# Attention edge phase (L3): stage lags on TensorE and VectorE re-cut, value transposes split off, numerator and denominator scans reordered

A Trainium2 kernel in raw Bass, reviewed for correctness before it was run.

## The reference

~~~python
import numpy as np
import jax
import jax.numpy as jnp
def _softmax(x, axis=-1):
    return jax.nn.softmax(x, axis=axis)
def _gelu(x):
    return jax.nn.gelu(x, approximate=True)
def _silu(x):
    return jax.nn.silu(x)
def _sigmoid(x):
    return jax.nn.sigmoid(x)
def _layernorm(x, axis=-1, eps=1e-05):
    m = jnp.mean(x, axis=axis, keepdims=True)
    v = jnp.var(x, axis=axis, keepdims=True)
    return (x - m) / jnp.sqrt(v + eps)
def _scatter_add(tgt, idx, src, axis=0):
    return tgt.at[idx].add(src)
def _segment_sum(src, seg, n):
    return jax.ops.segment_sum(src, seg, n)
kernel_name = 'mk_gnn_resnorm_d4_gnn_r8_596971'
def setup_inputs(seed: int=0):
    np.random.seed(seed)
    _w = jnp.asarray
    def _rec_inputs():
        import jax
        import jax.numpy as jnp
        _gk = jax.random.key(seed)
        x = -0.000202 + 1 * jax.random.normal(jax.random.fold_in(_gk, 1), (6250, 128), jnp.float32)
        _s = jax.random.randint(jax.random.fold_in(_gk, 2), (50000,), 0, 6250, jnp.int32)
        _d = jax.random.randint(jax.random.fold_in(_gk, 3), (50000,), 0, 6250, jnp.int32)
        _loop = jnp.arange(6250, dtype=jnp.int32)
        src = jnp.concatenate([_s, _d, _loop])
        dst = jnp.concatenate([_d, _s, _loop])
        _o = jnp.argsort(dst, stable=True)
        src = src[_o]
        dst = dst[_o]
        edge_weight = jax.random.uniform(jax.random.fold_in(_gk, 13), (106250,), jnp.float32, 0.0, 1)
        return (x, src, dst, edge_weight)
    x, src, dst, edge_weight = _rec_inputs()
    def _L0_gnn_setup():
        import jax, jax.numpy as jnp
        import numpy as np
        N_NODES = 6250
        N_EDGES = 100000
        D_IN = 128
        D_OUT = 128
        key = jax.random.key(seed)
        k1, k2, k3 = jax.random.split(key, 3)
        x = jax.random.normal(k1, (N_NODES, D_IN), dtype=jnp.float32)
        edge_index = jax.random.randint(k2, (2, N_EDGES), 0, N_NODES, dtype=jnp.int64)
        weight = jax.random.normal(k3, (2 * D_IN, D_OUT), dtype=jnp.float32) * (6.0 / (2 * D_IN + D_OUT)) ** 0.5
        return {'x': x, 'edge_index': edge_index, 'weight': weight}
    _L0_gnn_all = _L0_gnn_setup()
    _L0_gnn_in = {k: v for k, v in _L0_gnn_all.items() if k in ('weight',)}
    del _L0_gnn_all
    def _L1_gnn_setup():
        import jax, jax.numpy as jnp
        import numpy as np
        N = 12500
        E = 100000
        D = 128
        key = jax.random.key(seed)
        ks = jax.random.split(key, 12)
        s = lambda fan_in: 1.0 / np.sqrt(fan_in)
        return {'h': jax.random.normal(ks[0], (N, D), dtype=jnp.float32), 'w': jax.random.uniform(ks[1], (E,), dtype=jnp.float32), 'src': jax.random.randint(ks[2], (E,), 0, N, dtype=jnp.int32), 'dst': jax.random.randint(ks[3], (E,), 0, N, dtype=jnp.int32), 'W1': jax.random.uniform(ks[4], (2 * D + 1, D), jnp.float32, -s(2 * D + 1), s(2 * D + 1)), 'b1': jnp.zeros((D,), jnp.float32), 'W2': jax.random.uniform(ks[5], (D, D), jnp.float32, -s(D), s(D)), 'b2': jnp.zeros((D,), jnp.float32), 'U1': jax.random.uniform(ks[6], (2 * D, D), jnp.float32, -s(2 * D), s(2 * D)), 'c1': jnp.zeros((D,), jnp.float32), 'U2': jax.random.uniform(ks[7], (D, D), jnp.float32, -s(D), s(D)), 'c2': jnp.zeros((D,), jnp.float32)}
    _L1_gnn_all = _L1_gnn_setup()
    _L1_gnn_in = {k: v for k, v in _L1_gnn_all.items() if k in ('W1', 'b1', 'W2', 'b2', 'U1', 'c1', 'U2', 'c2')}
    del _L1_gnn_all
    def _L2_gnn_setup():
        import jax, jax.numpy as jnp
        import numpy as np
        N_NODES = 6250
        N_EDGES = 100000
        IN_CH = 128
        OUT_CH = 128
        MLP_HID = 64
        key = jax.random.key(seed)
        ks = jax.random.split(key, 8)
        x = jax.random.normal(ks[0], (N_NODES, IN_CH), dtype=jnp.float32)
        edge_index = jax.random.randint(ks[1], (2, N_EDGES), 0, N_NODES, dtype=jnp.int64)
        s1 = 1.0 / np.sqrt(2 * IN_CH)
        mlp_w1 = jax.random.uniform(ks[2], (2 * IN_CH, MLP_HID), jnp.float32, -s1, s1)
        mlp_b1 = jax.random.uniform(ks[3], (MLP_HID,), jnp.float32, -s1, s1)
        s2 = 1.0 / np.sqrt(MLP_HID)
        mlp_w2 = jax.random.uniform(ks[4], (MLP_HID, 1), jnp.float32, -s2, s2)
        mlp_b2 = jax.random.uniform(ks[5], (1,), jnp.float32, -s2, s2)
        s3 = 1.0 / np.sqrt(IN_CH)
        conv_w = jax.random.uniform(ks[6], (IN_CH, OUT_CH), jnp.float32, -s3, s3)
        conv_b = jnp.zeros((OUT_CH,), jnp.float32)
        return {'x': x, 'edge_index': edge_index, 'mlp_w1': mlp_w1, 'mlp_b1': mlp_b1, 'mlp_w2': mlp_w2, 'mlp_b2': mlp_b2, 'conv_w': conv_w, 'conv_b': conv_b}
    _L2_gnn_all = _L2_gnn_setup()
    _L2_gnn_in = {k: v for k, v in _L2_gnn_all.items() if k in ('mlp_w1', 'mlp_b1', 'mlp_w2', 'mlp_b2', 'conv_w', 'conv_b')}
    del _L2_gnn_all
    def _L3_gnn_setup():
        import jax, jax.numpy as jnp
        import numpy as np
        N = 6250
        E = 100000
        IN_DIM = 128
        HEADS = 4
        OUT_C = 32
        HC = HEADS * OUT_C
        key = jax.random.key(seed)
        ks = jax.random.split(key, 12)
        x = jax.random.normal(ks[0], (N, IN_DIM), dtype=jnp.float32)
        edge_index = jax.random.randint(ks[1], (2, E), 0, N, dtype=jnp.int64)
        s = 1.0 / np.sqrt(IN_DIM)
        Wq = jax.random.normal(ks[2], (IN_DIM, HC), dtype=jnp.float32) * s
        bq = jnp.zeros((HC,), dtype=jnp.float32)
        Wk = jax.random.normal(ks[3], (IN_DIM, HC), dtype=jnp.float32) * s
        bk = jnp.zeros((HC,), dtype=jnp.float32)
        Wv = jax.random.normal(ks[4], (IN_DIM, HC), dtype=jnp.float32) * s
        bv = jnp.zeros((HC,), dtype=jnp.float32)
        Wskip = jax.random.normal(ks[5], (IN_DIM, HC), dtype=jnp.float32) * s
        bskip = jnp.zeros((HC,), dtype=jnp.float32)
        Wbeta = jax.random.normal(ks[6], (3 * HC, 1), dtype=jnp.float32) * (1.0 / np.sqrt(3 * HC))
        return {'x': x, 'edge_index': edge_index, 'Wq': Wq, 'bq': bq, 'Wk': Wk, 'bk': bk, 'Wv': Wv, 'bv': bv, 'Wskip': Wskip, 'bskip': bskip, 'Wbeta': Wbeta}
    _L3_gnn_all = _L3_gnn_setup()
    _L3_gnn_in = {k: v for k, v in _L3_gnn_all.items() if k in ('Wq', 'bq', 'Wk', 'bk', 'Wv', 'bv', 'Wskip', 'bskip', 'Wbeta')}
    del _L3_gnn_all
    return {'x': x, 'src': src, 'dst': dst, 'edge_weight': edge_weight, 'L0_gnn_weight': _L0_gnn_in['weight'], 'L1_gnn_W1': _L1_gnn_in['W1'], 'L1_gnn_b1': _L1_gnn_in['b1'], 'L1_gnn_W2': _L1_gnn_in['W2'], 'L1_gnn_b2': _L1_gnn_in['b2'], 'L1_gnn_U1': _L1_gnn_in['U1'], 'L1_gnn_c1': _L1_gnn_in['c1'], 'L1_gnn_U2': _L1_gnn_in['U2'], 'L1_gnn_c2': _L1_gnn_in['c2'], 'L2_gnn_mlp_w1': _L2_gnn_in['mlp_w1'], 'L2_gnn_mlp_b1': _L2_gnn_in['mlp_b1'], 'L2_gnn_mlp_w2': _L2_gnn_in['mlp_w2'], 'L2_gnn_mlp_b2': _L2_gnn_in['mlp_b2'], 'L2_gnn_conv_w': _L2_gnn_in['conv_w'], 'L2_gnn_conv_b': _L2_gnn_in['conv_b'], 'L3_gnn_Wq': _L3_gnn_in['Wq'], 'L3_gnn_bq': _L3_gnn_in['bq'], 'L3_gnn_Wk': _L3_gnn_in['Wk'], 'L3_gnn_bk': _L3_gnn_in['bk'], 'L3_gnn_Wv': _L3_gnn_in['Wv'], 'L3_gnn_bv': _L3_gnn_in['bv'], 'L3_gnn_Wskip': _L3_gnn_in['Wskip'], 'L3_gnn_bskip': _L3_gnn_in['bskip'], 'L3_gnn_Wbeta': _L3_gnn_in['Wbeta']}
def reference(x, src, dst, edge_weight, L0_gnn_weight, L1_gnn_W1, L1_gnn_b1, L1_gnn_W2, L1_gnn_b2, L1_gnn_U1, L1_gnn_c1, L1_gnn_U2, L1_gnn_c2, L2_gnn_mlp_w1, L2_gnn_mlp_b1, L2_gnn_mlp_w2, L2_gnn_mlp_b2, L2_gnn_conv_w, L2_gnn_conv_b, L3_gnn_Wq, L3_gnn_bq, L3_gnn_Wk, L3_gnn_bk, L3_gnn_Wv, L3_gnn_bv, L3_gnn_Wskip, L3_gnn_bskip, L3_gnn_Wbeta):
    import jax
    import jax.numpy as jnp
    def _L0_gnn_ref(x, edge_index, weight):
        import jax, jax.numpy as jnp
        import numpy as np
        N_NODES = 6250
        N_EDGES = 100000
        D_IN = 128
        D_OUT = 128
        src = edge_index[0]
        dst = edge_index[1]
        n = x.shape[0]
        msgs = x[src]
        agg_sum = jax.ops.segment_sum(msgs, dst, num_segments=n)
        counts = jax.ops.segment_sum(jnp.ones((src.shape[0],), dtype=x.dtype), dst, num_segments=n)
        agg_mean = agg_sum / jnp.maximum(counts, 1.0)[:, None]
        h = jnp.concatenate([x, agg_mean], axis=-1)
        return h @ weight
    def _L1_gnn_ref(h, w, src, dst, W1, b1, W2, b2, U1, c1, U2, c2):
        import jax, jax.numpy as jnp
        import numpy as np
        N = 12500
        E = 100000
        D = 128
        n = h.shape[0]
        msg_in = jnp.concatenate([h[src], h[dst], w[:, None]], axis=1)
        msg = jax.nn.relu(msg_in @ W1 + b1) @ W2 + b2
        agg = jax.ops.segment_max(msg, dst, num_segments=n)
        deg = jax.ops.segment_sum(jnp.ones((dst.shape[0],), jnp.int32), dst, num_segments=n)
        agg = jnp.where((deg > 0)[:, None], agg, jnp.zeros((), h.dtype))
        upd_in = jnp.concatenate([h, agg], axis=1)
        return jax.nn.relu(upd_in @ U1 + c1) @ U2 + c2
    def _L2_gnn_ref(x, edge_index, mlp_w1, mlp_b1, mlp_w2, mlp_b2, conv_w, conv_b):
        import jax, jax.numpy as jnp
        import numpy as np
        N_NODES = 6250
        N_EDGES = 100000
        IN_CH = 128
        OUT_CH = 128
        MLP_HID = 64
        n = x.shape[0]
        row, col = (edge_index[0], edge_index[1])
        edge_feat = jnp.concatenate([x[row], x[col]], axis=-1)
        h = jax.nn.gelu(edge_feat @ mlp_w1 + mlp_b1, approximate=False)
        edge_weight = jax.nn.sigmoid(h @ mlp_w2 + mlp_b2)[:, 0]
        loop = jnp.arange(n, dtype=row.dtype)
        row_f = jnp.concatenate([row, loop])
        col_f = jnp.concatenate([col, loop])
        ew_f = jnp.concatenate([edge_weight, jnp.ones((n,), x.dtype)])
        deg = jax.ops.segment_sum(ew_f, col_f, num_segments=n)
        dinv = jnp.where(deg > 0, jax.lax.rsqrt(deg), 0.0)
        norm = dinv[row_f] * ew_f * dinv[col_f]
        xt = x @ conv_w
        msg = xt[row_f] * norm[:, None]
        out = jax.ops.segment_sum(msg, col_f, num_segments=n)
        return out + conv_b
    def _L3_gnn_ref(x, edge_index, Wq, bq, Wk, bk, Wv, bv, Wskip, bskip, Wbeta):
        import jax, jax.numpy as jnp
        import numpy as np
        N = 6250
        E = 100000
        IN_DIM = 128
        HEADS = 4
        OUT_C = 32
        HC = HEADS * OUT_C
        n = x.shape[0]
        src = edge_index[0]
        dst = edge_index[1]
        q = (x @ Wq + bq).reshape(n, HEADS, OUT_C)
        k = (x @ Wk + bk).reshape(n, HEADS, OUT_C)
        v = (x @ Wv + bv).reshape(n, HEADS, OUT_C)
        score = jnp.einsum('ehc,ehc->eh', q[dst], k[src]) / jnp.sqrt(jnp.asarray(OUT_C, dtype=x.dtype))
        m = jax.ops.segment_max(score, dst, num_segments=n)
        m = jnp.where(jnp.isfinite(m), m, 0.0)
        p = jnp.exp(score - m[dst])
        denom = jax.ops.segment_sum(p, dst, num_segments=n)
        alpha = p / jnp.maximum(denom[dst], 1e-16)
        msg = v[src] * alpha[:, :, None]
        out = jax.ops.segment_sum(msg, dst, num_segments=n)
        out = out.reshape(n, HC)
        x_r = x @ Wskip + bskip
        beta = jax.nn.sigmoid(jnp.concatenate([out, x_r, out - x_r], axis=-1) @ Wbeta)
        return beta * x_r + (1.0 - beta) * out
    edge_index = jnp.stack([src, dst])
    x = _layernorm(x + _L0_gnn_ref(x, edge_index, L0_gnn_weight), axis=-1)
    x = _layernorm(x + _L1_gnn_ref(x, edge_weight, src, dst, L1_gnn_W1, L1_gnn_b1, L1_gnn_W2, L1_gnn_b2, L1_gnn_U1, L1_gnn_c1, L1_gnn_U2, L1_gnn_c2), axis=-1)
    x = _layernorm(x + _L2_gnn_ref(x, edge_index, L2_gnn_mlp_w1, L2_gnn_mlp_b1, L2_gnn_mlp_w2, L2_gnn_mlp_b2, L2_gnn_conv_w, L2_gnn_conv_b), axis=-1)
    x = _layernorm(x + _L3_gnn_ref(x, edge_index, L3_gnn_Wq, L3_gnn_bq, L3_gnn_Wk, L3_gnn_bk, L3_gnn_Wv, L3_gnn_bv, L3_gnn_Wskip, L3_gnn_bskip, L3_gnn_Wbeta), axis=-1)
    return x
_drawn_inputs = setup_inputs
def setup_inputs(seed=0):
    import zlib
    import numpy as np
    out = dict(_drawn_inputs(seed))
    spreads = {'L1_gnn_b1': (0.0, 0.8),
     'L1_gnn_b2': (0.0, 0.36),
     'L1_gnn_c1': (0.0, 0.1),
     'L1_gnn_c2': (0.0, 0.1),
     'L2_gnn_conv_b': (0.0, 0.1),
     'L3_gnn_bq': (0.0, 0.705),
     'L3_gnn_bk': (0.0, 2.0),
     'L3_gnn_bv': (0.0, 0.1),
     'L3_gnn_bskip': (0.0, 0.1)}
    factors = {'edge_weight': 200.0, 'L2_gnn_mlp_w1': 5.279, 'L2_gnn_mlp_b1': 8.0, 'L2_gnn_mlp_w2': 4.758}
    for name, (base, spread) in spreads.items():
        noise = np.random.default_rng([zlib.crc32(name.encode()), seed]).standard_normal(out[name].shape)
        drawn = base * np.exp(spread * noise) if base else spread * noise
        out[name] = jnp.asarray(drawn.astype(out[name].dtype))
    for name, factor in factors.items():
        out[name] = (out[name] * factor).astype(out[name].dtype)
    return out
~~~

## The kernel before

This version passed the check below.

Parts that the change does not touch are left out, as marked.

~~~python
from contextlib import ExitStack
import numpy as np
import concourse.bass as bass
from concourse import mybir
F32 = mybir.dt.float32
I32 = mybir.dt.int32
BF16 = mybir.dt.bfloat16
ALU = mybir.AluOpType
ACT = mybir.ActivationFunctionType
AX = mybir.AxisListType.X
P = 128
N, E, D = 6250, 106250, 128
HID = 64
HEADS, HEAD = 4, 32
BT = 4
BE = BT * P
SLOTS = 4
TILES = -(-E // (P * BT * SLOTS)) * BT * SLOTS
BATCHES = TILES // BT
EP = TILES * P
NT = -(-N // (P * BT)) * BT
NP = NT * P
NB = NT // BT
NSLOTS = 3
FAR = -3.0e38
EPS = 1e-5
# ... lines 27 to 59 left out
class Phase:
# ... lines 61 to 64 left out
    def sb(self, name, shape, dtype=F32):
        return self.ctx.enter_context(self.nc.sbuf_tensor(f"{self.name}_{name}", shape, dtype))
    def ps(self, name, shape=(P, BE), dtype=F32):
        return self.ctx.enter_context(self.nc.psum_tensor(f"{self.name}_{name}", list(shape), dtype))
    def sem(self, name):
        s = self.nc.alloc_semaphore(name=f"{self.name}_{name}")
# ... lines 71 to 94 left out
def build(nc, d, out):
    with ExitStack() as ctx:
        def sb(name, shape, dtype=F32):
            return ctx.enter_context(nc.sbuf_tensor(name, shape, dtype))
        def dram(name, shape, dtype=F32):
            return nc.dram_tensor(name, shape, dtype, kind="Internal").ap()
# ... lines 101 to 122 left out
        g["w"], g["row"], g["wide"] = weights, rowsb, wide
        g["same"] = dram("same", [EP], BF16)
        g["fresh"] = dram("fresh", [EP], BF16)
        g["ends"] = dram("ends", [EP], BF16)
# ... lines 127 to 148 left out
def setup(nc, d, g):
# ... lines 150 to 175 left out
    with Phase(nc, "set") as ph:
# ... lines 177 to 199 left out
        def _(sp):
# ... lines 201 to 209 left out
            sp.wait_ge(s_mask, 1)
            sp.dma_start(chunk(g["same"]), g["same_c"][:, :]).then_inc(s_w, 16)
            sp.wait_ge(s_mask, 2)
            sp.dma_start(chunk(g["fresh"]), far[0][:, :]).then_inc(s_w, 16)
# ... lines 214 to 233 left out
        def _(pe):
            pe.wait_ge(s_id, 2)
            def turn(n, k, r):
                landed(pe, s_xs, k, r)
                room(pe, s_tc, n, NSLOTS)
                for t in range(BT):
                    m = pe.transpose(pT[k][:, cols(t)], xs[k][:, t, :], g["ident"][:, :])
                m.then_inc(s_tp, 1)
            pipeline(pe, NB, NSLOTS, [(0, turn)])
        @block.gpsimd
        def _(gp):
# ... lines 245 to 318 left out
def gatherer(gp, table, gath, idx, s_gath, s_idx, s_go, s_free):
    def gather(n, k, r):
# ... lines 321 to 323 left out
        for t in range(BT):
            gp.indirect_dma_start(out=gath[k][:, t, :], out_offset=None, in_=table,
                                  in_offset=bass.IndirectOffsetOnAxis(ap=idx[k][:, t:t + 1], axis=0)).then_inc(s_gath[k], 16)
    pipeline(gp, BATCHES, SLOTS, [(0, gather)])
def indexer(v, g, idx, s_idx, s_gath):
    for k in range(SLOTS):
        v.tensor_copy(idx[k][:, :], g["src"][:, k * BT:(k + 1) * BT]).then_inc(s_idx, 1)
    def ahead(n, k, r):
        landed(v, s_gath, k, r, BT)
        v.tensor_copy(idx[k][:, :], g["src"][:, bass.ds((n + SLOTS) * BT, BT)]).then_inc(s_idx, 1)
    return ahead
def start_of(acc, n, k):
    return 0.0 if isinstance(n, int) and n == 0 else acc[(k - 1) % len(acc)][:, BE - 1:BE]
def edges_sum(nc, g, name, table, ew):
    with Phase(nc, name) as ph:
# ... lines 339 to 344 left out
        pB = [ph.ps(f"pB{k}") for k in range(2)]
        s_turn, s_scan, s_ret, s_back, s_scale = (ph.sem(n) for n in ("turn", "scan", "ret", "back", "scale"))
        s_mask, s_out = ph.slot_sems("mask", SLOTS), ph.slot_sems("out", SLOTS)
        run = g["run"].rearrange("(p t) f -> p t f", p=P)
# ... lines 349 to 351 left out
        def _(sp):
            def load(n, k, r):
                room(sp, s_scan, n, SLOTS)
                sp.dma_start(mask[k][:, :], g["same"][bass.ds(n * BE, BE)].unsqueeze(0).to_broadcast([P, BE])).then_inc(s_mask[k], 16)
            pipeline(sp, BATCHES, SLOTS, [(0, load)])
        @block.gpsimd
        def _(gp):
            gatherer(gp, table, gath, idx, s_gath, s_idx, s_go, s_free)
        @block.tensor
        def _(pe):
            def turn(n, k, r):
                if ew is None:
                    landed(pe, s_gath, k, r, BT)
# ... lines 365 to 370 left out
                m.then_inc(s_turn, 1)
            def ret(n, k, r):
                need(pe, s_scan, n)
                room(pe, s_back, n, 2)
                for t in range(BT):
                    m = pe.transpose(pB[k % 2][:, cols(t)], acc[k][:, cols(t)], g["ident"][:, :])
                m.then_inc(s_ret, 1)
            pipeline(pe, BATCHES, SLOTS, [(0, turn), (1, ret)])
        @block.vector
        def _(v):
            def scan(n, k, r):
                need(v, s_turn, n)
                landed(v, s_mask, k, r)
                room(v, s_ret, n, SLOTS)
                room(v, s_scan, n, 1)
                v.tensor_tensor_scan(acc[k][:, :], mask[k][:, :], pT[k % 2][:, :], start_of(acc, n, k),
                                     ALU.mult, ALU.add).then_inc(s_scan, 1)
            pipeline(v, BATCHES, SLOTS, [(0, scan), (0, indexer(v, g, idx, s_idx, s_gath))])
        @block.scalar
        def _(act):
# ... lines 391 to 396 left out
            def store(n, k, r):
                need(act, s_ret, n)
                stored(act, s_out, k, r)
                act.activation(rows(back[k][:, :, :]), pB[k % 2][:, :], ACT.Copy).then_inc(s_back, 1)
                need(act, s_back, n)
                act.dma_start(run[:, bass.ds(n * BT, BT), :], back[k][:, :, :]).then_inc(s_out[k], 16)
            pipeline(act, BATCHES, SLOTS, ([] if ew is None else [(0, scale)]) + [(2, store)])
            for k in range(SLOTS):
                act.wait_ge(s_out[k], 16 * BATCHES // SLOTS)
def mask_load(sp, table, mask, s_mask, s_free):
    def load(n, k, r):
        room(sp, s_free, n, SLOTS)
        sp.dma_start(mask[k][:, :], table[bass.ds(n * BE, BE)].unsqueeze(0).to_broadcast([P, BE])).then_inc(s_mask[k], 16)
    return load
def edges_max(nc, d, g):
    w = g["w"]
    with Phase(nc, "L1") as ph:
        gath, idx, s_gath, s_idx, s_go = edge_buffers(ph, D)
        slot = lambda name, width=BE, dtype=F32: [ph.sb(f"{name}{k}", [P, width], dtype) for k in range(SLOTS)]
        weight = ph.sb("weight", [P, TILES])
        same, fresh = slot("same", BE, BF16), slot("fresh", BE, BF16)
        seed, sent, dest, pre, hid, acc, back = (slot(n) for n in ("seed", "sent", "dest", "pre", "hid", "acc", "back"))
        pA = [ph.ps(f"pA{k}") for k in range(2)]
        pS = [ph.ps(f"pS{k}") for k in range(2)]
        pM = [ph.ps(f"pM{k}") for k in range(2)]
        pB = [ph.ps(f"pB{k}") for k in range(2)]
        s_wt, s_sent, s_turn, s_turns, s_dest, s_pre, s_hid, s_msg, s_max, s_ret, s_back = (ph.sem(n) for n in
            ("wt", "sent", "turn", "turns", "dest", "pre", "hid", "msg", "max", "ret", "back"))
        s_same, s_fresh, s_seed, s_out = (ph.slot_sems(n, SLOTS) for n in ("same", "fresh", "seed", "out"))
        run = g["run"].rearrange("(p t) f -> p t f", p=P)
        seeds = g["seed"].rearrange("(p t) f -> p t f", p=P)
        block = ph.block()
        @block.sync
        def _(sp):
            sp.dma_start(weight[:, :], d["weight"]).then_inc(s_wt, 16)
            def load_seed(n, k, r):
                room(sp, s_turns, n, SLOTS)
                sp.dma_start(seed[k][:, :].rearrange("p (t f) -> p t f", t=BT), seeds[:, bass.ds(n * BT, BT), :]).then_inc(s_seed[k], 16)
            pipeline(sp, BATCHES, SLOTS, [(0, load_seed), (0, mask_load(sp, g["same"], same, s_same, s_dest)),
                                          (0, mask_load(sp, g["fresh"], fresh, s_fresh, s_max))])
        @block.gpsimd
        def _(gp):
            gatherer(gp, g["tab"], gath, idx, s_gath, s_idx, s_go, s_sent)
        @block.tensor
        def _(pe):
            def turn_seed(n, k, r):
# ... lines 443 to 446 left out
                m.then_inc(s_turns, 1)
            def turn(n, k, r):
                need(pe, s_sent, n)
                room(pe, s_pre, n, 2)
# ... lines 451 to 453 left out
            def message(n, k, r):
                need(pe, s_hid, n)
                room(pe, s_max, n, 2)
                pe.matmul(pM[k % 2][:, :], w["W2"][:, :], hid[k][:, :], start=True, stop=True).then_inc(s_msg, 1)
            def ret(n, k, r):
                need(pe, s_max, n)
                room(pe, s_back, n, 2)
                for t in range(BT):
                    m = pe.transpose(pB[k % 2][:, cols(t)], acc[k][:, cols(t)], g["ident"][:, :])
                m.then_inc(s_ret, 1)
            pipeline(pe, BATCHES, SLOTS, [(0, turn_seed), (0, turn), (1, message), (2, ret)])
        @block.vector
        def _(v):
            def add_weight(n, k, r):
# ... lines 468 to 472 left out
                a.then_inc(s_sent, 1)
            def spread(n, k, r):
                need(v, s_turns, n)
                landed(v, s_same, k, r)
                room(v, s_dest, n, 1)
                room(v, s_pre, n, SLOTS)
                v.tensor_tensor_scan(dest[k][:, :], same[k][:, :], pS[k % 2][:, :], start_of(dest, n, k), ALU.mult, ALU.add).then_inc(s_dest, 1)
            def add_dest(n, k, r):
                need(v, s_turn, n)
# ... lines 482 to 484 left out
            def top(n, k, r):
                need(v, s_msg, n)
                landed(v, s_fresh, k, r)
                room(v, s_max, n, 1)
                room(v, s_ret, n, SLOTS)
                v.tensor_tensor_scan(acc[k][:, :], fresh[k][:, :], pM[k % 2][:, :], start_of(acc, n, k), ALU.add, ALU.max).then_inc(s_max, 1)
            v.wait_ge(s_wt, 16)
            ahead = indexer(v, g, idx, s_idx, s_gath)
            pipeline(v, BATCHES, SLOTS, [(0, add_weight), (0, ahead), (0, spread), (0, add_dest), (2, top)])
        @block.scalar
        def _(act):
# ... lines 496 to 499 left out
            def store(n, k, r):
                need(act, s_ret, n)
                stored(act, s_out, k, r)
                act.activation(back[k][:, :], pB[k % 2][:, :], ACT.Copy).then_inc(s_back, 1)
                need(act, s_back, n)
                act.dma_start(run[:, bass.ds(n * BT, BT), :], back[k][:, :].rearrange("p (t f) -> p t f", t=BT)).then_inc(s_out[k], 16)
            pipeline(act, BATCHES, SLOTS, [(0, relu), (3, store)])
            for k in range(SLOTS):
                act.wait_ge(s_out[k], 16 * BATCHES // SLOTS)
def edges_gate(nc, g, z):
    w = g["w"]
    H = slice(0, HID)
    with Phase(nc, "L2a") as ph:
        gath, idx, s_gath, s_idx, s_go = edge_buffers(ph, HID)
        slot = lambda name, width=BE, dtype=F32, p=HID: [ph.sb(f"{name}{k}", [p, width], dtype) for k in range(SLOTS)]
        same, seed = slot("same", BE, BF16), slot("seed", BT * HID, F32, P)
        dest, pre, hid = (slot(n) for n in ("dest", "pre", "hid"))
        pA = [ph.ps(f"pA{k}") for k in range(2)]
        pS = [ph.ps(f"pS{k}") for k in range(2)]
        pZ = [ph.ps(f"pZ{k}") for k in range(2)]
        s_turn, s_turns, s_dest, s_pre, s_hid, s_dot, s_z, s_tgo = (ph.sem(n) for n in
            ("turn", "turns", "dest", "pre", "hid", "dot", "z", "tgo"))
        s_same, s_seed = (ph.slot_sems(n, SLOTS) for n in ("same", "seed"))
        seeds = g["seed"].rearrange("(p t) f -> p t f", p=P)
        block = ph.block()
        @block.sync
        def _(sp):
            def load_seed(n, k, r):
                room(sp, s_turns, n, SLOTS)
                sp.dma_start(seed[k][:, :].rearrange("p (t f) -> p t f", t=BT), seeds[:, bass.ds(n * BT, BT), 0:HID]).then_inc(s_seed[k], 16)
            def load_same(n, k, r):
                room(sp, s_dest, n, SLOTS)
                sp.dma_start(same[k][:, :], g["same"][bass.ds(n * BE, BE)].unsqueeze(0).to_broadcast([HID, BE])).then_inc(s_same[k], 16)
            pipeline(sp, BATCHES, SLOTS, [(0, load_seed), (0, load_same)])
        @block.gpsimd
        def _(gp):
            gatherer(gp, g["tab_h"], gath, idx, s_gath, s_idx, s_go, s_turn)
        @block.tensor
        def _(pe):
            def turn(n, k, r):
                landed(pe, s_seed, k, r)
                room(pe, s_dest, n, 2)
# ... lines 542 to 551 left out
            def dot(n, k, r):
# ... lines 553 to 556 left out
                m.then_inc(s_dot, 1)
            pipeline(pe, BATCHES, SLOTS, [(0, turn), (2, dot)])
        @block.vector
        def _(v):
            def spread(n, k, r):
                need(v, s_turns, n)
                landed(v, s_same, k, r)
                room(v, s_dest, n, 1)
                room(v, s_pre, n, SLOTS)
                v.tensor_tensor_scan(dest[k][:, :], same[k][:, :], pS[k % 2][H, :], start_of(dest, n, k), ALU.mult, ALU.add).then_inc(s_dest, 1)
            def add_dest(n, k, r):
                need(v, s_turn, n)
# ... lines 569 to 571 left out
            def keep(n, k, r):
                need(v, s_dot, n)
                v.tensor_copy(z[:, bass.ds(n * BT, BT)], pZ[k % 2][:, 0:BT]).then_inc(s_z, 1)
            ahead = indexer(v, g, idx, s_idx, s_gath)
            pipeline(v, BATCHES, SLOTS, [(0, spread), (0, add_dest), (0, ahead), (3, keep)])
        @block.scalar
        def _(act):
            def gelu(n, k, r):
                need(act, s_pre, n)
                room(act, s_dot, n, SLOTS)
                act.activation(hid[k][:, :], pre[k][:, :], ACT.Gelu).then_inc(s_hid, 1)
            pipeline(act, BATCHES, SLOTS, [(0, gelu)])
def degrees(nc, g, ew):
    with Phase(nc, "deg") as ph:
# ... lines 586 to 612 left out
                act.activation(lin[j % 2][0:width, :], pT[j % 2][0:width, 0:P], ACT.Copy).then_inc(s_lin, 1)
                need(act, s_lin, j)
                act.dma_start(g["ew"].rearrange("(t l) a -> t (l a)", l=P)[j * P:j * P + width, :], lin[j % 2][0:width, :]).then_inc(s_ld[j % 2], 16)
            for k in range(2):
                act.wait_ge(s_ld[k], 16 * len(range(k, wide_t, 2)))
            act.dma_start(c[:, :], g["ew"].rearrange("(p i) a -> p (i a)", p=P)).then_inc(s_c, 16)
            act.wait_ge(s_run, 1)
            act.dma_start(g["ew"].rearrange("(p i) a -> p (i a)", p=P), run[:, :]).then_inc(s_c, 16)
            act.wait_ge(s_c, 32)
            act.sem_inc(s_run, 1)
            act.wait_ge(s_deg, 1)
            act.activation(deg[:, :], deg[:, :], ACT.Sqrt).then_inc(s_deg, 1)
        @block.tensor
        def _(pe):
            pe.wait_ge(s_sig, 1)
            for j in range(wide_t):
                width = min(P, TILES - j * P)
                room(pe, s_lin, j, 2)
                pe.transpose(pT[j % 2][0:width, 0:P], ew[:, j * P:j * P + width], g["ident"][:, :]).then_inc(s_t, 1)
            pe.wait_ge(s_v, 2)
            pe.transpose(pE[0:1, 0:P], run[:, TILES - 1:TILES], g["ident"][:, :])
            pe.transpose(pE[0:1, P:2 * P], open_[:, TILES - 1:TILES], g["ident"][:, :]).then_inc(s_pe, 1)
            pe.wait_ge(s_v, 5)
            pe.matmul(pC[:, 0:1], carry[0:1, 0:P], g["ones"][0:1, 0:1], start=True, stop=True).then_inc(s_pe, 1)
        @block.vector
        def _(v):
            link = Chain(v, s_v)
            v.wait_ge(s_c, 16)
            link(v.tensor_tensor_scan(run[:, :], g["same_c"][:, :], c[:, :], 0.0, ALU.mult, ALU.add))
            link(v.tensor_tensor_scan(open_[:, :], g["same_c"][:, :], g["same_c"][:, :], 1.0, ALU.mult, ALU.min))
            v.wait_ge(s_pe, 1)
            link(v.memset(carry[:, :], 0.0))
            link(v.tensor_copy(ends[:, :, :].rearrange("a b c -> a (b c)"), pE[0:1, 0:2 * P]))
            link(v.tensor_tensor_scan(carry[0:1, 1:P + 1], ends[0:1, 1, :], ends[0:1, 0, :], 0.0, ALU.mult, ALU.add))
            v.wait_ge(s_pe, 2)
            link(v.tensor_copy(cin[:, :], pC[:, 0:1]))
            v.scalar_tensor_tensor(run[:, :], open_[:, :], cin[:, 0:1], run[:, :], ALU.mult, ALU.add).then_inc(s_run, 1)
            def keep(n, k, r):
                landed(v, s_gath, k, r, BT)
                v.tensor_copy(deg[:, bass.ds(n * BT, BT)], got[k][:, :]).then_inc(s_got, 1)
            pipeline(v, NB, NSLOTS, [(0, keep)])
            v.wait_ge(s_got, NB)
            link(v.tensor_tensor(deg[:, :], deg[:, :], g["has"][:, :], ALU.mult))
            v.tensor_scalar(deg[:, :], deg[:, :], 1.0, None, ALU.add).then_inc(s_deg, 1)
            v.wait_ge(s_deg, 2)
            link(v.reciprocal(g["dinv"][:, :], deg[:, :]))
            def scale(n, k, r):
                stored(v, s_out, k, r)
                v.tensor_tensor(xs[k][:, :, :], g["xt"][:, bass.ds(n * BT, BT), :],
                                g["dinv"][:, bass.ds(n * BT, BT)].unsqueeze(2).to_broadcast([P, BT, D]), ALU.mult).then_inc(s_xs, 1)
            pipeline(v, NB, NSLOTS, [(0, scale)])
        @block.gpsimd
        def _(gp):
            gp.wait_ge(s_run, 2)
            def fetch(n, k, r):
                room(gp, s_got, n, NSLOTS)
                gp.tensor_copy(idx[k][:, :], g["last_e"][:, bass.ds(n * BT, BT)]).then_inc(s_ix, 1)
                need(gp, s_ix, n)
                gp.sem_inc(s_go, 1)
                for t in range(BT):
                    gp.indirect_dma_start(out=got[k][:, t:t + 1], out_offset=None, in_=g["ew"],
                                          in_offset=bass.IndirectOffsetOnAxis(ap=idx[k][:, t:t + 1], axis=0)).then_inc(s_gath[k], 16)
            pipeline(gp, NB, NSLOTS, [(0, fetch)])
        @block.sync
        def _(sp):
            tab = g["tab"].rearrange("(p t) f -> p t f", p=P)
            def store(n, k, r):
                need(sp, s_xs, n)
                sp.dma_start(tab[:, bass.ds(n * BT, BT), :], xs[k][:, :, :]).then_inc(s_out[k], 16)
            pipeline(sp, NB, NSLOTS, [(0, store)])
            for k in range(NSLOTS):
                sp.wait_ge(s_out[k], 16 * len(range(k, NB, NSLOTS)))
def edges_attention(nc, g):
    with Phase(nc, "L3") as ph:
        gath, idx, s_gath, s_idx, s_go = edge_buffers(ph, 2 * D)
        slot = lambda name, width=BE, dtype=F32, c=2: [ph.sb(f"{name}{k}", [P, width], dtype) for k in range(c)]
        same, fresh, ends = (slot(n, BE, BF16, SLOTS) for n in ("same", "fresh", "ends"))
        seed = slot("seed", BE, F32, SLOTS)
        dest, prod, top, ref, diff, prob, pv, num, den = (slot(n, w, F32, c) for n, w, c in (
            ("dest", BE, 2), ("prod", BE, 2), ("top", BE, 2), ("ref", BE, 2), ("diff", BE + 1, 2), ("prob", BE + 1, 2),
            ("pv", BE, 1), ("num", BE, 2), ("den", BE, 2)))
        pv = pv[0]
        start, zero = slot("start", 2, F32, 1)[0], slot("zero", 1, F32, 1)[0]
        back = [ph.sb(f"back{k}", [P, BT, W3]) for k in range(SLOTS)]
        blocks = ph.sb("blocks", [P, P])
        pS, pK, pB, pD = (ph.ps(n) for n in ("pS", "pK", "pB", "pD"))
        pV = [ph.ps(f"pV{k}") for k in range(2)]
        pC = [ph.ps(f"pC{k}") for k in range(2)]
        (s_c, s_cc, s_turns, s_turnk, s_turnv, s_dest, s_prod, s_score, s_top, s_ref, s_diff, s_prob, s_pv, s_init, s_num, s_den,
         s_ret, s_back, s_col) = (ph.sem(n) for n in ("c", "cc", "turns", "turnk", "turnv", "dest", "prod", "score", "top", "ref",
                                      "diff", "prob", "pv", "init", "num", "den", "ret", "back", "col"))
        s_same, s_fresh, s_ends, s_seed, s_out = (ph.slot_sems(n, SLOTS) for n in ("same", "fresh", "ends", "seed", "out"))
        run = g["run3"].rearrange("(p t) f -> p t f", p=P)
        seeds = g["seed"].rearrange("(p t) f -> p t f", p=P)
        block = ph.block()
        @block.sync
        def _(sp):
            def load_seed(n, k, r):
                room(sp, s_turns, n, SLOTS)
                sp.dma_start(seed[k][:, :].rearrange("p (t f) -> p t f", t=BT), seeds[:, bass.ds(n * BT, BT), :]).then_inc(s_seed[k], 16)
            pipeline(sp, BATCHES, SLOTS, [(0, load_seed), (0, mask_load(sp, g["same"], same, s_same, s_den)),
                                          (0, mask_load(sp, g["fresh"], fresh, s_fresh, s_top)),
                                          (0, mask_load(sp, g["ends"], ends, s_ends, s_ref))])
        @block.gpsimd
        def _(gp):
            gatherer(gp, g["tab_kv"], gath, idx, s_gath, s_idx, s_go, s_turnv)
        @block.tensor
        def _(pe):
            def turn(n, k, r):
                landed(pe, s_seed, k, r)
                room(pe, s_dest, n, 1)
                for t in range(BT):
                    m = pe.transpose(pS[:, cols(t)], seed[k][:, cols(t)], g["ident"][:, :])
                m.then_inc(s_turns, 1)
                landed(pe, s_gath, k, r, BT)
                room(pe, s_prod, n, 1)
                for t in range(BT):
                    m = pe.transpose(pK[:, cols(t)], gath[k][:, t, 0:D], g["ident"][:, :])
                m.then_inc(s_turnk, 1)
                room(pe, s_pv, n, 2)
                for t in range(BT):
                    m = pe.transpose(pV[k % 2][:, cols(t)], gath[k][:, t, D:2 * D], g["ident"][:, :])
                m.then_inc(s_turnv, 1)
            def score(n, k, r):
                need(pe, s_prod, n)
                room(pe, s_diff, n, 2)
                pe.matmul(pC[k % 2][:, :], blocks[:, :], prod[k % 2][:, :], start=True, stop=True).then_inc(s_score, 1)
            def ret(n, k, r):
                need(pe, s_num, n)
                need(pe, s_den, n)
                room(pe, s_back, n, 1)
                for t in range(BT):
                    pe.transpose(pB[:, cols(t)], num[k % 2][:, cols(t)], g["ident"][:, :])
                for t in range(BT):
                    m = pe.transpose(pD[:, cols(t)], den[k % 2][:, cols(t)], g["ident"][:, :])
                m.then_inc(s_ret, 1)
            pe.wait_ge(s_cc, HEADS)
            pipeline(pe, BATCHES, SLOTS, [(0, turn), (0, score), (2, ret)])
        @block.vector
        def _(v):
            v.memset(blocks[:, :], 0.0).then_inc(s_c, 1)
            v.memset(zero[:, :], 0.0).then_inc(s_c, 1)
            v.wait_ge(s_c, 2)
            for h in range(HEADS):
                part = slice(h * HEAD, (h + 1) * HEAD)
                v.memset(blocks[part, part], float(HEAD) ** -0.5).then_inc(s_cc, 1)
            def spread(n, k, r):
                need(v, s_turns, n)
                landed(v, s_same, k, r)
                room(v, s_dest, n, 1)
                room(v, s_prod, n, 2)
                v.tensor_tensor_scan(dest[k % 2][:, :], same[k][:, :], pS[:, :], start_of(dest, n, k % 2), ALU.mult, ALU.add).then_inc(s_dest, 1)
            def query(n, k, r):
                need(v, s_turnk, n)
                need(v, s_dest, n)
                room(v, s_score, n, 2)
                v.tensor_tensor(prod[k % 2][:, :], pK[:, :], dest[k % 2][:, :], ALU.mult).then_inc(s_prod, 1)
            def peak(n, k, r):
                need(v, s_score, n)
                landed(v, s_fresh, k, r)
                room(v, s_top, n, 1)
                room(v, s_ref, n, 2)
                v.tensor_tensor_scan(top[k % 2][:, :], fresh[k][:, :], pC[k % 2][:, :], start_of(top, n, k % 2), ALU.add, ALU.max).then_inc(s_top, 1)
            def reference(n, k, r):
                landed(v, s_ends, k, r)
                need(v, s_top, n)
                room(v, s_diff, n, 1)
                v.tensor_tensor_scan(ref[k % 2][:, ::-1], ends[k][:, ::-1], top[k % 2][:, ::-1], FAR, ALU.add, ALU.max).then_inc(s_ref, 1)
            def distance(n, k, r):
                need(v, s_ref, n)
                room(v, s_prob, n, 2)
                v.tensor_tensor(diff[k % 2][:, 0:BE], pC[k % 2][:, :], ref[k % 2][:, :], ALU.subtract).then_inc(s_diff, 1)
            def step_back(n, k, r):
                need(v, s_ref, n)
                room(v, s_prob, n, 2)
                if isinstance(n, int) and n == 0:
                    v.memset(diff[k % 2][:, BE:BE + 1], 0.0).then_inc(s_col, 1)
                else:
                    v.scalar_tensor_tensor(diff[k % 2][:, BE:BE + 1], ref[(k - 1) % 2][:, BE - 1:BE], ref[k % 2][:, 0:1], zero[:, :],
                                           ALU.subtract, ALU.min).then_inc(s_col, 1)
            def weigh(n, k, r):
                need(v, s_prob, n)
                need(v, s_turnv, n)
                room(v, s_num, n, 1)
                v.tensor_tensor(pv[:, :], pV[k % 2][:, :], prob[k % 2][:, 0:BE], ALU.mult).then_inc(s_pv, 1)
            def rescale(n, k, r):
                room(v, s_den, n, 1)
                if isinstance(n, int) and n == 0:
                    v.memset(start[:, :], 0.0).then_inc(s_init, 1)
                else:
                    v.tensor_tensor(start[:, 0:1], num[(k - 1) % 2][:, BE - 1:BE], prob[k % 2][:, BE:BE + 1], ALU.mult)
                    v.tensor_tensor(start[:, 1:2], den[(k - 1) % 2][:, BE - 1:BE], prob[k % 2][:, BE:BE + 1], ALU.mult).then_inc(s_init, 1)
            def total(n, k, r):
                landed(v, s_same, k, r)
                need(v, s_init, n)
                need(v, s_pv, n)
                room(v, s_ret, n, 2)
                v.tensor_tensor_scan(num[k % 2][:, :], same[k][:, :], pv[:, :], start[:, 0:1], ALU.mult, ALU.add).then_inc(s_num, 1)
                v.tensor_tensor_scan(den[k % 2][:, :], same[k][:, :], prob[k % 2][:, 0:BE], start[:, 1:2], ALU.mult, ALU.add).then_inc(s_den, 1)
            ahead = indexer(v, g, idx, s_idx, s_gath)
            pipeline(v, BATCHES, SLOTS, [(0, spread), (1, weigh), (0, query), (1, rescale), (1, total), (0, peak), (0, ahead), (0, reference),
                                         (0, step_back), (0, distance)])
        @block.scalar
        def _(act):
            def exps(n, k, r):
                need(act, s_diff, n)
                need(act, s_col, n)
                room(act, s_den, n, 2)
                act.activation(prob[k % 2][:, :], diff[k % 2][:, :], ACT.Exp).then_inc(s_prob, 1)
            def store(n, k, r):
                need(act, s_ret, n)
                stored(act, s_out, k, r)
                act.activation(back[k][:, :, 0:D], pB[:, :].rearrange("p (t f) -> p t f", t=BT), ACT.Copy)
                act.activation(back[k][:, :, D:W3], pD[:, 0:BE:HEAD].rearrange("p (t h) -> p t h", t=BT), ACT.Copy).then_inc(s_back, 1)
                need(act, s_back, n)
                act.dma_start(run[:, bass.ds(n * BT, BT), :], back[k][:, :, :]).then_inc(s_out[k], 16)
            pipeline(act, BATCHES, SLOTS, [(0, exps), (2, store)])
            for k in range(SLOTS):
                act.wait_ge(s_out[k], 16 * BATCHES // SLOTS)
def nodes(nc, g, layer, out):
    w, row, wide = g["w"], g["row"], g["wide"]
    width = W3 if layer == 3 else D
    table = g["run3"] if layer == 3 else g["run"]
    nxt = [("W1s", None, g["tab"]), ("M1s", None, g["tab_h"]), ("Wkv", "bkv", g["tab_kv"]), None][layer]
    seed_w = [("W1d", "b1"), ("M1d", "m1"), ("Wq", "bq"), None][layer]
    last_layer = layer == 3
    tw = w[nxt[0]].shape[1] if nxt else 0
    sw = w[seed_w[0]].shape[1] if nxt else 0
    with Phase(nc, f"N{layer}") as ph:
        slot = lambda name, shape, dtype=F32: [ph.sb(f"{name}{k}", shape, dtype) for k in range(NSLOTS)]
        idx = slot("idx", [P, BT], I32)
        got = ph.sb("got", [P, NT, width])
        agg, y, xn = (slot(n, [P, BT, D]) for n in ("agg", "y", "xn"))
        xT = slot("xT", [P, BE]) if layer != 2 else None
        aT = slot("aT", [P, BE]) if layer in (0, 1) else None
        uT = slot("uT", [P, BE]) if layer == 1 else None
        if not last_layer:
            idf, xn_T, seed, tab = slot("idf", [P, BT], I32), slot("xnT", [P, BE]), slot("seed", [P, BT, D]), slot("tab", [P, BT, tw])
        sq = ph.sb("sq", [P, BT, D])
        minus, var, inv, std = (ph.sb(n, [P, BT]) for n in ("minus", "var", "inv", "std"))
        if layer >= 2:
            part = ph.sb("part", [P, BT, D])
        if last_layer:
            part2 = ph.sb("part2", [P, BT, D])
            dot, beta = ph.sb("dot", [P, BT]), ph.sb("beta", [P, BT])
            inv_den = ph.sb("inv_den", [P, BT, HEADS])
            w_out, w_skip = ph.sb("w_out", [P, D]), ph.sb("w_skip", [P, D])
        pA, pU, pY, pX, pQ = (ph.ps(n) for n in ("pA", "pU", "pY", "pX", "pQ"))
        pT = [ph.ps(f"pT{j}") for j in range(2)]
        (s_ix, s_if, s_go, s_gz, s_agg, s_turn, s_aT, s_xs, s_u, s_uT, s_y, s_dot, s_beta, s_sum, s_bias, s_var, s_std, s_inv, s_xn,
         s_turnx, s_xnT, s_keep, s_tab, s_tabc, s_seedc, s_prep, s_norm, s_att, s_mix, s_zero, s_pre, s_ago) = (ph.sem(n) for n in (
            "ix", "if", "go", "gz", "agg", "turn", "aT", "xs", "u", "uT", "y", "dot", "beta", "sum", "bias", "var", "std", "inv", "xn",
            "turnx", "xnT", "keep", "tab", "tabc", "seedc", "prep", "norm", "att", "mix", "zero", "pre", "ago"))
        s_got, s_scat, s_tout = (ph.slot_sems(n, NSLOTS) for n in ("got", "scat", "tout"))
        block = ph.block()
        over = lambda a, n, m=D: a.unsqueeze(2).to_broadcast([P, n, m])
        tiled = lambda a: a.unsqueeze(1).to_broadcast([P, BT, D])
        now = lambda a, n: a[:, bass.ds(n * BT, BT)]
        now3 = lambda a, n: a[:, bass.ds(n * BT, BT), :]
        per_slot = lambda k: len(range(k, NB, NSLOTS))
        @block.gpsimd
        def _(gp):
            if not last_layer and sw < D:
                for k in range(NSLOTS):
                    gp.memset(seed[k][:, :, :], 0.0).then_inc(s_zero, 1)
            def fetch(n, k, r):
                stored(gp, s_got, k, r, BT)
                gp.tensor_copy(idx[k][:, :], now(g["last"], n)).then_inc(s_ix, 1)
                need(gp, s_ix, n)
                gp.sem_inc(s_go, 1)
                for t in range(BT):
                    gp.indirect_dma_start(out=got[:, n * BT + t, :], out_offset=None, in_=table,
                                          in_offset=bass.IndirectOffsetOnAxis(ap=idx[k][:, t:t + 1], axis=0)).then_inc(s_got[k], 16)
            def scatter(n, k, r):
                stored(gp, s_scat, k, r, BT)
                gp.tensor_copy(idf[k][:, :], now(g["first"], n)).then_inc(s_if, 1)
                need(gp, s_if, n)
                need(gp, s_seedc, n)
                gp.sem_inc(s_gz, 1)
                for t in range(BT):
                    gp.indirect_dma_start(out=g["seed"], out_offset=bass.IndirectOffsetOnAxis(ap=idf[k][:, t:t + 1], axis=0),
                                          in_=seed[k][:, t, :], in_offset=None, bounds_check=EP - 1, oob_is_err=False).then_inc(s_scat[k], 16)
            for n in range(NB):
                fetch(n, n % NSLOTS, n // NSLOTS)
            if not last_layer:
                pipeline(gp, NB, NSLOTS, [(0, scatter)])
                for k in range(NSLOTS):
                    gp.wait_ge(s_scat[k], 16 * BT * per_slot(k))
        @block.sync
        def _(sp):
            if last_layer:
                full, rest = N // NT, N % NT
                def store(n, k, r):
                    need(sp, s_xn, n)
                    sp.dma_start(now3(out[0:full * NT, :].rearrange("(p t) f -> p t f", t=NT), n), xn[k][0:full, :, :]).then_inc(s_tout[k], 16)
                pipeline(sp, NB, NSLOTS, [(0, store)])
                for k in range(NSLOTS):
                    sp.wait_ge(s_tout[k], 16 * per_slot(k))
                need(sp, s_keep, NB - 1)
                sp.dma_start(out[full * NT:N, :].unsqueeze(0), g["x"][full:full + 1, 0:rest, :]).then_inc(s_tout[0], 16)
                sp.wait_ge(s_tout[0], 16 * (per_slot(0) + 1))
            else:
# ... lines 915 to 1115 left out
_WEIGHTS = ["L0_gnn_weight", "L1_gnn_W1", "L1_gnn_b1", "L1_gnn_W2", "L1_gnn_b2", "L1_gnn_U1", "L1_gnn_c1", "L1_gnn_U2", "L1_gnn_c2",
            "L2_gnn_mlp_w1", "L2_gnn_mlp_b1", "L2_gnn_mlp_w2", "L2_gnn_mlp_b2", "L2_gnn_conv_w", "L2_gnn_conv_b",
            "L3_gnn_Wq", "L3_gnn_bq", "L3_gnn_Wk", "L3_gnn_bk", "L3_gnn_Wv", "L3_gnn_bv", "L3_gnn_Wskip", "L3_gnn_bskip", "L3_gnn_Wbeta"]
def kernel(**inputs):
# ... lines 1120 to 1144 left out
    d = {n: nc.dram_tensor("in_" + n, a.shape, _mybir.dt.from_np(a.dtype), kind="ExternalInput").ap() for n, a in arrays.items()}
    out = nc.dram_tensor("out_0", (N, D), F32, kind="ExternalOutput").ap()
# ... lines 1147 to 1150 left out
~~~

## The change

The change deepens the software pipeline of `edges_attention`, so that VectorE waits less on the chain of score, running maximum, exponential and weighted sum. The maximum, reference and difference steps move to lag 1, and the rescale, weigh and total steps move to lag 2. On TensorE the value transposes become their own stage `turn_values` at lag 1, and `ret` moves to lag 3. The denominator scan now runs before the numerator scan because it does not need `pv`, and the waits for the end of a batch's totals move from `s_den` to `s_num`.

~~~diff
--- before.py
+++ after.py
@@ -709,9 +709,9 @@
         def _(sp):
             def load_seed(n, k, r):
                 room(sp, s_turns, n, SLOTS)
                 sp.dma_start(seed[k][:, :].rearrange("p (t f) -> p t f", t=BT), seeds[:, bass.ds(n * BT, BT), :]).then_inc(s_seed[k], 16)
-            pipeline(sp, BATCHES, SLOTS, [(0, load_seed), (0, mask_load(sp, g["same"], same, s_same, s_den)),
+            pipeline(sp, BATCHES, SLOTS, [(0, load_seed), (0, mask_load(sp, g["same"], same, s_same, s_num)),
                                           (0, mask_load(sp, g["fresh"], fresh, s_fresh, s_top)),
                                           (0, mask_load(sp, g["ends"], ends, s_ends, s_ref))])
         @block.gpsimd
         def _(gp):
@@ -728,8 +728,9 @@
                 room(pe, s_prod, n, 1)
                 for t in range(BT):
                     m = pe.transpose(pK[:, cols(t)], gath[k][:, t, 0:D], g["ident"][:, :])
                 m.then_inc(s_turnk, 1)
+            def turn_values(n, k, r):
                 room(pe, s_pv, n, 2)
                 for t in range(BT):
                     m = pe.transpose(pV[k % 2][:, cols(t)], gath[k][:, t, D:2 * D], g["ident"][:, :])
                 m.then_inc(s_turnv, 1)
@@ -746,9 +747,9 @@
                 for t in range(BT):
                     m = pe.transpose(pD[:, cols(t)], den[k % 2][:, cols(t)], g["ident"][:, :])
                 m.then_inc(s_ret, 1)
             pe.wait_ge(s_cc, HEADS)
-            pipeline(pe, BATCHES, SLOTS, [(0, turn), (0, score), (2, ret)])
+            pipeline(pe, BATCHES, SLOTS, [(0, turn), (0, score), (1, turn_values), (3, ret)])
         @block.vector
         def _(v):
             v.memset(blocks[:, :], 0.0).then_inc(s_c, 1)
             v.memset(zero[:, :], 0.0).then_inc(s_c, 1)
@@ -795,24 +796,24 @@
                 need(v, s_turnv, n)
                 room(v, s_num, n, 1)
                 v.tensor_tensor(pv[:, :], pV[k % 2][:, :], prob[k % 2][:, 0:BE], ALU.mult).then_inc(s_pv, 1)
             def rescale(n, k, r):
-                room(v, s_den, n, 1)
+                room(v, s_num, n, 1)
                 if isinstance(n, int) and n == 0:
                     v.memset(start[:, :], 0.0).then_inc(s_init, 1)
                 else:
                     v.tensor_tensor(start[:, 0:1], num[(k - 1) % 2][:, BE - 1:BE], prob[k % 2][:, BE:BE + 1], ALU.mult)
                     v.tensor_tensor(start[:, 1:2], den[(k - 1) % 2][:, BE - 1:BE], prob[k % 2][:, BE:BE + 1], ALU.mult).then_inc(s_init, 1)
             def total(n, k, r):
                 landed(v, s_same, k, r)
                 need(v, s_init, n)
+                room(v, s_ret, n, 2)
+                v.tensor_tensor_scan(den[k % 2][:, :], same[k][:, :], prob[k % 2][:, 0:BE], start[:, 1:2], ALU.mult, ALU.add).then_inc(s_den, 1)
                 need(v, s_pv, n)
-                room(v, s_ret, n, 2)
                 v.tensor_tensor_scan(num[k % 2][:, :], same[k][:, :], pv[:, :], start[:, 0:1], ALU.mult, ALU.add).then_inc(s_num, 1)
-                v.tensor_tensor_scan(den[k % 2][:, :], same[k][:, :], prob[k % 2][:, 0:BE], start[:, 1:2], ALU.mult, ALU.add).then_inc(s_den, 1)
             ahead = indexer(v, g, idx, s_idx, s_gath)
-            pipeline(v, BATCHES, SLOTS, [(0, spread), (1, weigh), (0, query), (1, rescale), (1, total), (0, peak), (0, ahead), (0, reference),
-                                         (0, step_back), (0, distance)])
+            pipeline(v, BATCHES, SLOTS, [(1, peak), (0, spread), (1, reference), (0, query), (0, ahead), (1, step_back), (1, distance),
+                                         (2, rescale), (2, weigh), (2, total)])
         @block.scalar
         def _(act):
             def exps(n, k, r):
                 need(act, s_diff, n)
~~~

## The check

The check is the build for the chip, then a run in the instruction-level simulator with its race detector on. The run must end, and the outputs must be finite and agree with the reference within bounds. The ways it can end:

A. it passes
B. a data race: two accesses to the same memory (SBUF, PSUM or DRAM) that nothing orders, a PSUM bank conflict among them
C. a semaphore race: a wait that different increments can meet, or an increment or clear that is not ordered with a wait and can change what the wait sees
D. deadlock or hang: instructions wait on each other for ever, whether the build finds the cycle, the simulator stops, or the run times out
E. NaN or inf turns up in an output or on the way
F. wrong values: finite, but they differ from the reference by more than the check allows
G. a read of memory that was never written or still holds another tile's data, or an access out of bounds
H. the build refuses the kernel: no space, an operand or instruction that the hardware rules do not allow, or a check of the builder such as low-precision accumulation
I. the chip stops the program with an error

## The review, before the run

The bodies of `room`, `need` and `landed` are not shown, so their meaning is taken from use. `room(s, n, 2)` guards two-deep buffers, so it waits for batch n-2. `need(s, n)` waits for batch n. There are 832 tiles, hence BATCHES = 208.

**`prob`, column BE (least trust).** ACT writes it in `exps(n)`: `act.activation(prob[k % 2][:, :], ...)`. VectorE reads it in `rescale(n)`, as `prob[k % 2][:, BE:BE + 1]`, twice. `rescale` itself waits only on `room(v, s_num, n, 1)`, a VectorE semaphore. The wait on ACT is `need(v, s_prob, n)`, and it stands in `weigh`.

The old list ran `(1, weigh)` before `(1, rescale)`, so `rescale` inherited that wait. The new list is `(2, rescale), (2, weigh), (2, total)`, so the read now comes before the wait.

Other routes that could order it, at VectorE trip i where `rescale(i-2)` runs:
- `step_back(i-1)` and `distance(i-1)` have `room(v, s_prob, n, 2)`. This gives s_prob >= i-2, so only `exps(i-3)` is known to be done.
- `weigh(i-3)` in the previous trip gives the same bound.
- `spread(i)` waits for PE's `turn(i)`, which follows `ret(i-4)`. That waits for `store(i-5)`, which ACT issues in its trip i-3 after `exps(i-3)`. The bound is again i-3.
- - `peak(i-1)` waits for `score(i-1)`, which depends on `distance(i-3)` and not directly on ACT.
- The mask loads and gathers wait on `s_num`, `s_top`, `s_ref`, `s_turnv` and `s_idx` from four batches back.

Every route stops one batch short. At trip 3, `rescale(1)` reads prob[1] with only `exps(0)` known to be done. Batch 0 escapes through the memset. In simulated time the exponential probably finishes first, because a `weigh` and two scans lie between `distance(n)` and `rescale(n)`. Values would then be right, but no semaphore orders the write and the read, and a race detector reports that.

**Other `prob` accesses.** `weigh` and the den scan come after `need(v, s_prob, n)`. Overwriting by `exps(n)` waits `room(act, s_den, n, 2)`. The den scan follows `rescale` and `weigh` of its batch, so this is safe.

**`start`, `num`, `den`.** `s_num` now comes from the last scan. In-order completion covers den, the same reliance as `s_back` on the second of two activations. `room(v, s_ret, n, 2)` still precedes both scans. Safe.

**`pv`.** `weigh` waits for `s_num` of n-1 and the num scan waits for `s_pv` of n. Safe.

**`same`.** The num scan is its last reader, and the load now frees on `s_num`. Safe.

**`gath`.** It is freed by `s_turnv`, and `turn_values(n)` follows `turn(n)` on PE. `turn` has already waited for the gather. Safe.

**`diff`, `ref`, `top`, `dest`, `prod`.** Their waits are unchanged and parity follows each stage's own n. `step_back` still precedes `distance`, so `room(v, s_diff, n, 1)` covers both readers of `ref`. Safe.

**PSUM.** Four single tensors plus two pairs make eight banks. `pV` is guarded by `s_pv` at depth 2, `pC` by `s_diff` at depth 2, `pS` by `s_dest`, `pK` by `s_prod`, and `pB`/`pD` by `s_back` at depth 1. Safe.

**Deadlock.** PE trip i waits at most for `query(i)`, `distance(i-2)`, `weigh(i-3)`, `total(i-3)` and `store(i-4)`. VectorE reaches those by trips i, i-1, i-1 and i-1, and ACT reaches the store in trip i-2. VectorE trip i needs `turn(i)`, `score(i-1)`, `turn_values(i-2)`, `ret(i-4)` and `exps(i-2)`, all earlier. No cycle was found.

**Semaphores.** Each stage semaphore keeps one producer and one increment per batch. Slot semaphores cannot run ahead, since each reload waits for the last reader. Lag 3 is already used by `store` in L1.

**Build, bounds, numerics.** There are no new shapes or operands. The arithmetic is the same, with only the scan order changed.

A 6%, B 87%, C 2%, D 2%, E 0.5%, F 1.5%, G 0.5%, H 0.3%, I 0.2%

Forecast: B.

## The result

The version failed with a data race.

~~~text
RaceCondition: Single-core race (core 0)
READ(L3_prob1) without proper synchronization with prior op WRITE(L3_prob1) which is Activation instruction #2906, but this READ is only synchronized with Activation instructions through #2905.
Prior Instruction I-10262 : ACT Activation wait:S[L3_col]>=2 out=[dt.float32@L3_prob1_set:[[513, 128], [1, 513]]] in=[dt.float32@L3_diff1_set:[[513, 128], [1, 513]], 0, 1, 0] func=ActivationFunctionType.Exp  update:S[L3_prob]++1
Current Instruction I-9822 : DVE TensorTensor wait:S[L3_num]>=1 out=[dt.float32@L3_start0_set:[[2, 128], [1, 1]]] in=[dt.float32@L3_num0_set+511:[[512, 128], [1, 1]], dt.float32@L3_prob1_set+512:[[513, 128], [1, 1]]] op=AluOpType.mult 
~~~

## The repair

A later version passed the same check. Against the failing version:

~~~diff
--- before.py
+++ after.py
@@ -791,18 +791,19 @@
                 else:
                     v.scalar_tensor_tensor(diff[k % 2][:, BE:BE + 1], ref[(k - 1) % 2][:, BE - 1:BE], ref[k % 2][:, 0:1], zero[:, :],
                                            ALU.subtract, ALU.min).then_inc(s_col, 1)
             def weigh(n, k, r):
                 need(v, s_prob, n)
                 need(v, s_turnv, n)
                 room(v, s_num, n, 1)
                 v.tensor_tensor(pv[:, :], pV[k % 2][:, :], prob[k % 2][:, 0:BE], ALU.mult).then_inc(s_pv, 1)
             def rescale(n, k, r):
+                need(v, s_prob, n)
                 room(v, s_num, n, 1)
                 if isinstance(n, int) and n == 0:
                     v.memset(start[:, :], 0.0).then_inc(s_init, 1)
                 else:
                     v.tensor_tensor(start[:, 0:1], num[(k - 1) % 2][:, BE - 1:BE], prob[k % 2][:, BE:BE + 1], ALU.mult)
                     v.tensor_tensor(start[:, 1:2], den[(k - 1) % 2][:, BE - 1:BE], prob[k % 2][:, BE:BE + 1], ALU.mult).then_inc(s_init, 1)
             def total(n, k, r):
                 landed(v, s_same, k, r)
                 need(v, s_init, n)
~~~

## Why

**The fault.** ACT writes `prob` in `exps`: `act.activation(prob[k % 2][:, :], diff[k % 2][:, :], ACT.Exp).then_inc(s_prob, 1)`. That covers all BE + 1 = 513 columns. VectorE reads the last column in `rescale`, as `prob[k % 2][:, BE:BE + 1]`. In the failing version `rescale` waits only on `room(v, s_num, n, 1)`, a semaphore that VectorE itself raises.

The wait that orders the two, `need(v, s_prob, n)`, stands in `weigh`. The old stage list had `(1, weigh), (0, query), (1, rescale)`, so `rescale(n)` ran after `weigh(n)` on the same engine and inherited the wait. The new list ends `(2, rescale), (2, weigh), (2, total)`. The read now comes before the only wait that covered it.

**The message, decoded.**
- The current instruction waits `S[L3_num]>=1`, writes `L3_start0` column 0, and reads `L3_num0_set+511` and `L3_prob1_set+512`. That is the first multiply of `rescale(1)`: `num[0]` at BE - 1 times `prob[1]` at BE.
- The prior instruction is an `Exp` that waits `S[L3_col]>=2` and writes 513 columns of `L3_prob1`. `s_col` rises once per batch, so this is `exps(1)`.
- VectorE is ordered only through ACT instruction #2905, one before #2906. ACT's list is `[(0, exps), (2, store)]`, so the activation before `exps(1)` is `exps(0)`.

**Why exactly one short.** With lag 2, `rescale(1)` falls in VectorE trip 3. The last `s_prob` wait before it there is `room(v, s_prob, n, 2)` in `step_back(2)` and `distance(2)`, which asks for one increment, that is `exps(0)`. `weigh(0)` in trip 2 asks for the same. Batch 0 cannot show the race, because `rescale(0)` is a memset of `start` and reads no `prob`. Batch 1 is therefore the first that can.

**The repair.** One line, `need(v, s_prob, n)` at the head of `rescale`, makes VectorE wait for the increment attached to the very activation that writes `prob[n % 2]`. Both multiplies follow it, so both reads are covered. This cures the fault: it supplies the missing order and does not merely move the read. The same wait in `weigh` now repeats one already met. For batch 0 the new wait protects nothing in `rescale`, since only the memset follows there and `weigh(0)` has its own wait.

No other line differs between the failing and the passing version. So the rest of the change is not what the check objected to, among it `turn_values`, the lag of 3 for `ret`, the den-before-num order, and the moves from `s_den` to `s_num` in `mask_load` and `rescale`. All of them are still in the version that passed.

Placing `weigh` before `rescale` in the list again should also restore the order (not run).

**Not settled.** The message reports missing order, not a wrong value. No run shows whether the read would come before the write in a later batch or on a chip. The bodies of `need`, `room` and `pipeline` are left out. Their meaning is taken from use, and the counts in the message agree with it.

## On a chip

It is a real hazard on a chip: the Trainium skill's "The Big Picture" page says that engines run in parallel, ordered only by semaphores, and that unsynchronised access to the same memory is a real hazard. If ACT fell behind, `rescale` would take the factor of two batches earlier, or for batch 1 bytes that `exps` had not yet written, and a running sum carried across that batch boundary would be wrong wherever the factor read differs from the right one. By the code the read normally comes much later than the write, so the harm may be rare; no chip run is shown.

## The review in hindsight

The review was right, down to the batch: "At trip 3, `rescale(1)` reads prob[1] with only `exps(0)` known to be done." The deciding step was to ask which wait had ordered ACT's write before the read in the old list. It found that `rescale` had only borrowed the wait from `weigh`, and then bounded every other route from ACT to VectorE instead of assuming that one of them would serve.

One statement is too narrow. It says that "a `weigh` and two scans lie between `distance(n)` and `rescale(n)`". `distance(1)` runs in VectorE trip 2 and `rescale(1)` in trip 3, so `peak(2)`, `spread(3)`, `reference(2)`, `query(3)`, the index copy, `step_back(2)` and `distance(2)` lie between as well. The slack is larger than stated. This does not touch the forecast, because slack in time is not order.

## What to carry to other kernels

When the stages of one engine's list are reordered, list for each stage every buffer that another engine writes, and find the wait on that writer inside the stage itself or in a stage that still runs before it. A wait that a stage inherits from an earlier stage no longer covers it once the two swap places, unless some other wait gives the same bound. To test whether some other wait covers the read, work out the batch number that it guarantees: here `room(v, s_prob, n, 2)` on the right semaphore came out one batch short.
